# A change to a kernel

A Trainium2 kernel in raw Bass. Each change is traced through the code before it is run; then its result is given, and at the end why.

## The inputs

From the reference program:

~~~python
kernel_name = 'mk_seq_postln_d1_jaxref_r4_817bd3'
~~~

The reference program's inputs, by name, type and shape:

~~~text
L0_attn_x: float32 [4, 2048, 256]
L0_attn_in_proj_w: float32 [1024, 256]
L0_attn_in_proj_b: float32 [1024]
L0_attn_conv_w: float32 [512, 4]
L0_attn_conv_b: float32 [512]
L0_attn_A_log: float32 [16, 512]
L0_attn_D: float32 [512]
L0_attn_x_proj_w: float32 [96, 512]
L0_attn_dt_proj_w: float32 [512, 64]
L0_attn_dt_proj_b: float32 [512]
L0_attn_out_proj_w: float32 [256, 512]
L0_attn_out_proj_b: float32 [256]
L0_ffn_gate_w: float32 [256, 16]
L0_ffn_gate_b: float32 [16]
L0_ffn_shared_wg: float32 [256, 128]
L0_ffn_shared_wu: float32 [256, 128]
L0_ffn_shared_wd: float32 [128, 256]
L0_ffn_experts_wg: float32 [16, 256, 128]
L0_ffn_experts_wu: float32 [16, 256, 128]
L0_ffn_experts_wd: float32 [16, 128, 256]
~~~

## The kernel

This version passes the check below. Parts that the changes do not touch are left out, as marked.

~~~python
from contextlib import ExitStack
import concourse.bass as bass
from concourse import mybir
F32 = mybir.dt.float32
BF16 = mybir.dt.bfloat16
U32 = mybir.dt.uint32
ALU = mybir.AluOpType
ACT = mybir.ActivationFunctionType
P = 128
T = 512
NB, L, DM = 4, 2048, 256
NW = L // T
UNITS = NB * NW
DI = 512
CH = DI // P
KT = DM // P
NS = 16
TAPS = 4
HALO = TAPS - 1
RANK = 64
TT = T // P
# ... lines 22 to 27 left out
FACTORS = len(LOG1P)
LOGS = 4 * FACTORS
NORM = 16
POOL_HC = (1, 3, 5, 8, 10, 12)
ITEMS = CH * NS
HS = 8
# ... lines 34 to 40 stand in the diff
def number(unit):
    return count(unit, 1, 0)
def loads(unit):
    j, k = unit
    return 16 * (k // 2 + 1) if isinstance(j, int) else j * 16 + 16 * (k // 2 + 1)
def later(unit, n=1):
    return (unit[0], unit[1] + n)
def batch(unit):
    j, k = unit
    if isinstance(j, int):
        return k % NB
    half = j % 2
    return half * 2 + k if k < 2 else half * (-2) + k
def wait(eng, sem, value):
    if not isinstance(value, int) or value > 0:
        eng.wait_ge(sem, value)
def mamba(nc, d):
    with ExitStack() as ctx:
        def sb(name, shape, dt=F32):
            return ctx.enter_context(nc.sbuf_tensor(name, shape, dt))
        def psum(name, shape):
            return ctx.enter_context(nc.psum_tensor(name, shape, F32))
        def sem(name):
# ... lines 64 to 72 stand in the diff
        d_skip = sb("d_skip", [P, CH])
# ... lines 74 to 83 stand in the diff
        dg_inv = sb("dg_inv", [P, CH, len(POOL_HC), P])
        dg_tap = sb("dg_tap", [P, CH, TAPS, P])
        dg_skip = sb("dg_skip", [P, CH, P])
        carry = sb("carry", [P, NB, CH, NS])
        halo = sb("halo", [P, NB, CH, HALO])
        x_t = sb("x_t", [P, 2, KT, T])
        x_tok = sb("x_tok", [P, TT, DM])
        x_in = sb("x_in", [P, CH, HALO + T])
        x_conv = sb("x_conv", [P, 2, CH, T])
        dt = sb("dt", [P, 2, CH, T])
        gate = sb("gate", [P, CH, T])
        poly = sb("poly", [P, 2, T])
# ... lines 96 to 114 stand in the diff
        x1_out = sem("x1_out")
        slots_zeroed = sem("slots_zeroed")
        ident_ready = sem("ident_ready")
        pick_ready = sem("pick_ready")
        zeroed = sem("zeroed")
        shifts_ready = sem("shifts_ready")
# ... lines 121 to 124 left out
        emptied = [sem(f"work_emptied{q}") for q in range(2)]
# ... lines 126 to 131 left out
        softplus_step = sem("softplus_step")
        high_ready = sem("high_ready")
        split_step = sem("split_step")
        dt_ready = sem("dt_ready")
        u_ready = sem("u_ready")
        a_ready = sem("a_ready")
# ... lines 138 to 144 stand in the diff
        gated = sem("gated")
        norm_step = sem("norm_step")
        std_ready = sem("std_ready")
        NP, NV = CH * len(POOL_HC), CH * (NS - len(POOL_HC))
        def on_pool(m):
            return m % NS in POOL_HC
        def pool_before(m):
            return sum(on_pool(k) for k in range(m))
        def vector_before(m):
            return m - pool_before(m)
        PARTS = {"x": 2, "o": 4, "c": 4, "dl": 4, "bc": 4}
# ... lines 156 to 164 stand in the diff
        class Plan:
            def __init__(self, kinds, offset, per=0):
                self.tiles = [t for t, _ in PLACE if t[0] in kinds or t in kinds]
                self.offset, self.per = offset, per
            def parts_at(self, m):
                return [(t, m - WHERE[t]) for t in self.tiles if 0 <= m - WHERE[t] < parts_of(t)]
            def whole_at(self, m):
                return [t for t in self.tiles if m - WHERE[t] == parts_of(t) - 1]
            def has(self, tile):
                return tile in self.tiles
            def bank(self, tile):
                return (self.offset + self.tiles.index(tile)) % 2
# ... lines 177 to 190 stand in the diff
            for t in tiles:
                most[plan.bank(t)] = t
            for bank, t in most.items():
                eng.wait_ge(emptied[bank], plan.before(t, unit) + 1)
        def hc_wait(eng, unit, m):
            if on_pool(m):
# ... lines 197 to 211 stand in the diff
                unit_program((j, 1), inner)
                unit_program((j, 2), inner)
            unit_program((0, UNITS - 1), last)
        WEIGHTS = ["w_in", "w_x", "w_dt", "w_out", "b_out", "b_in", "taps", "b_conv", "d_skip", "b_dt", "a_log"]
        holders = dict(w_in=w_in, w_x=w_x, w_dt=w_dt, w_out=w_out, b_out=b_out, b_in=b_in, taps=taps,
                       b_conv=b_conv, d_skip=d_skip, b_dt=b_dt, a_log=a_log)
# ... lines 218 to 222 left out
        def _(sp):
# ... lines 224 to 228 left out
            def unit_program(u, plan):
                nq = (u[1] + 1) % 2
                if plan is second:
                    sp.wait_ge(zeroed, 6)
                sp.dma_start(d["x_slots"][:, bass.ds(number(u) * ZERO, ZERO)],
                             zeros[:].unsqueeze(1).to_broadcast([P, ZERO, DM])).then_inc(slots_zeroed, 16)
                if plan is not last:
                    if plan is not second:
                        prev = later(u, -1)
                        sp.wait_ge(emptied[inner.bank("z3")], inner.before("z3", prev) + 1)
                    sp.dma_start(x_t[:, nq], d["x_t"][number(later(u))]).then_inc(x_t_in[nq], 16)
                if plan is not second:
                    sp.wait_ge(norm_step, count(u, NORM, 0))
                    sp.dma_start(d["x1"][number(later(u, -1))], x_tok[:]).then_inc(x1_out, 16)
# ... lines 243 to 245 left out
            sp.wait_ge(norm_step, NORM * UNITS)
            sp.dma_start(d["x1"][UNITS - 1], x_tok[:]).then_inc(x1_out, 16)
            sp.wait_ge(x1_out, 16 * UNITS)
            sp.wait_ge(slots_zeroed, 16 * UNITS)
        @block.gpsimd
# ... lines 251 to 260 stand in the diff
            nc.gpsimd.affine_select(out=ident[:], in_=ident[:], compare_op=ALU.not_equal, fill=1.0, base=0,
                                    pattern=[[-1, P]], channel_multiplier=1).then_inc(ident_ready, 1)
            for n, row in enumerate((0, 64, 96)):
                wait(pool, pick_ready, n)
                nc.gpsimd.affine_select(out=pick[:], in_=pick[:], compare_op=ALU.not_equal, fill=1.0, base=-row,
                                        pattern=[[-1, 2 * NS]], channel_multiplier=1).then_inc(pick_ready, 1)
            def make_u(u, m):
                c, s = divmod(m, NS)
                if m == 0:
                    pool.wait_ge(x_conv_ready, count(u, 2, 2))
                if c == 0:
# ... lines 272 to 287 stand in the diff
                nc.gpsimd.tensor_tensor(dt[:, nq, c], dt[:, nq, c], poly[:, c % 2], ALU.add).then_inc(dt_ready, 1)
            def unit_program(u, plan):
                for m in range(ITEMS):
                    nu, nm = after(u, m, LEAD)
                    if not (plan is last and m + LEAD >= ITEMS):
                        make_u(nu, nm)
                    pu, pm = before(u, m, 1)
                    if on_pool(pm) and not (plan is second and m == 0):
                        make_hc(pu, pm)
                    if plan is not last and m in ADD_RELU_AT:
                        add_relu(u, ADD_RELU_AT.index(m))
                    if plan is not second and m == 3:
                        add_relu(later(u, -1), CH - 1)
# ... lines 301 to 305 left out
        @block.scalar
        def _(act):
            act.wait_ge(weights_in, ALL_WEIGHTS)
            nc.scalar.activation(a_mat[:], a_log[:], ACT.Exp).then_inc(a_exp, 1)
            def make_a(u, m):
# ... lines 311 to 318 stand in the diff
                bank = plan.bank(t)
                kind = t[0]
                if t in ("dl", "bc"):
                    act.wait_ge(filled[bank], plan.before(t, u) + 1)
                    if t == "dl":
# ... lines 324 to 330 stand in the diff
                    act.wait_ge(filled[bank], plan.before(t, u) + 1)
# ... lines 332 to 341 stand in the diff
                    nc.scalar.activation(x_in[:, c, HALO:], work[:, bank], ACT.Identity,
                                         bias=b_in[:, c:c + 1]).then_inc(emptied[bank], 1)
                elif kind == "c":
                    act.wait_ge(filled[bank], plan.before(t, u) + 1)
                    if c == 0:
                        wait(act, u_ready, count(u, ITEMS, 0))
                    nc.scalar.activation(x_conv[:, nq, c], work[:, bank], ACT.Identity,
                                         bias=b_conv[:, c:c + 1]).then_inc(emptied[bank], 1)
                elif kind == "z":
                    act.wait_ge(filled[bank], plan.before(t, u) + 1)
                    wait(act, gated, count(u if c == CH - 1 else n, CH, c + 1 - CH))
                    nc.scalar.activation(gate[:, c], work[:, bank], ACT.Identity,
                                         bias=b_in[:, CH + c:CH + c + 1]).then_inc(emptied[bank], 1)
                elif kind == "d":
                    act.wait_ge(filled[bank], plan.before(t, u) + 1)
                    if c == 0:
                        wait(act, a_ready, count(u, ITEMS, 0))
                        act.wait_ge(halo_moved, count(n, 2, 2))
                    nc.scalar.activation(x_arg[:, c], work[:, bank], ACT.Abs, bias=b_dt[:, c:c + 1]).then_inc(abs_done, 1)
                    nc.scalar.activation(dt[:, nq, c], work[:, bank], ACT.Relu,
                                         bias=b_dt[:, c:c + 1]).then_inc(emptied[bank], 1)
            def exp_neg(u, c):
                n = later(u)
                act.wait_ge(abs_done, count(n, CH, c + 1))
                nc.scalar.activation(x_arg[:, c], x_arg[:, c], ACT.Exp, scale=-1.0).then_inc(exp_neg_ready, 1)
            def squared(u, f):
                n = later(u)
                c, k = divmod(f, FACTORS)
                act.wait_ge(exp_neg_ready, count(n, CH, c + 1))
                wait(act, softplus_step, count(n, LOGS, f - 1))
                nc.scalar.activation(square[:, f % 2], x_arg[:, c], ACT.Square, scale=ROOT_SCALE,
# ... lines 373 to 379 stand in the diff
                    if t[0] != "o":
                        tile(u, plan, t)
                if plan.has("c0") and m in (26, 32):
                    half = (m - 26) // 6 * 2
                    emptied_all(act, plan, u, [f"c{c}" for c in (half, half + 1)])
                    two = x_conv[:, nq, half:half + 2]
                    nc.scalar.activation(two, two, ACT.Silu).then_inc(x_conv_ready, 1)
                if m == 18 and plan.has("o0"):
                    root(later(u, -1))
                if plan.has("d0"):
                    if 44 <= m < 44 + CH:
                        exp_neg(u, m - 44)
                    if 46 <= m < 46 + LOGS:
                        squared(u, m - 46)
                if m == 56 and plan.has("z0"):
                    emptied_all(act, plan, u, ["z0", "z1"])
                    nc.scalar.activation(gate[:, 0:2], gate[:, 0:2], ACT.Silu).then_inc(gate_ready, 1)
                if m == 60:
                    news = [z for z in ("z2", "z3") if plan.has(z)]
                    emptied_all(act, plan, u, news)
                    two = gate[:, int(news[0][1]):int(news[-1][1]) + 1]
# ... lines 401 to 414 stand in the diff
        @block.tensor
        def _(pe):
# ... lines 417 to 430 stand in the diff
                    wait(pe, gated, count(u, CH, c - 1))
                    if c == 0:
                        pe.wait_ge(x_conv_ready, count(u, 2, 2))
                    nc.tensor.matmul(y_ps[:, c % 2], dg_skip[:, c], x_conv[:, u[1] % 2, c], start=True, stop=False)
                hc_wait(pe, u, m)
                by = dg_inv[:, c, POOL_HC.index(s)] if on_pool(m) else ident[:]
                nc.tensor.matmul(y_ps[:, c % 2], by, hc[:, m % HCS], start=False,
                                 stop=(s == NS - 1)).then_inc(summed, 1)
            def tile(u, plan, t, part):
                n, q, nq = later(u), u[1] % 2, (u[1] + 1) % 2
                bank = plan.bank(t)
                if part == 0:
                    wait(pe, emptied[bank], plan.before(t, u))
                out = work[:, bank]
# ... lines 445 to 451 stand in the diff
                    m, k = int(t[1]), part
                    mm = nc.tensor.matmul(out, w_in[:, k, m * P:(m + 1) * P], x_t[:, nq, k], start=(k == 0), stop=(k == KT - 1))
                elif t[0] == "z":
                    m = int(t[1]) + CH
                    src = q if t == "z3" else nq
                    for k in range(KT):
                        mm = nc.tensor.matmul(out, w_in[:, k, m * P:(m + 1) * P], x_t[:, src, k], start=(k == 0), stop=(k == KT - 1))
                elif t[0] == "c":
                    c, k = int(t[1]), part
                    if k == 0:
                        pe.wait_ge(halo_moved, count(n, 2, 1))
                        emptied_all(pe, plan, u, [f"x{c}"])
                    mm = nc.tensor.matmul(out, dg_tap[:, c, k], x_in[:, c, k:k + T], start=(k == 0), stop=(k == TAPS - 1))
                elif t == "dl":
# ... lines 466 to 468 left out
                    mm = nc.tensor.matmul(work[0:RANK, bank], w_x[:, c, 0:RANK], x_conv[:, nq, c], start=(c == 0), stop=(c == CH - 1))
                elif t == "bc":
                    c = part
                    mm = nc.tensor.matmul(out, w_x[:, c, RANK:], x_conv[:, nq, c], start=(c == 0), stop=(c == CH - 1))
                elif t[0] == "d":
                    c = int(t[1])
                    emptied_all(pe, plan, u, ["dl"])
                    mm = nc.tensor.matmul(out, w_dt[:, c * P:(c + 1) * P], dt_low, start=True, stop=True)
                elif t[0] == "o":
                    if part == 0:
                        pe.wait_ge(gated, count(u, CH, 0))
                    tt, rest_of_it = divmod(part, 2)
                    tok = (2 * int(t[1]) + tt) * P
                    o = work[:, bank, tt * DM:(tt + 1) * DM]
                    if not rest_of_it:
                        nc.tensor.matmul(o, ones[:], b_out[:], start=True, stop=False)
                    for c in (range(1, CH) if rest_of_it else (0,)):
                        mm = nc.tensor.matmul(o, y_gated[:, c, tok:tok + P], w_out[:, c], start=False, stop=(c == CH - 1))
                if part == parts_of(t) - 1:
                    mm.then_inc(filled[bank], 1)
            def weave(u, plan, m):
                for t, part in plan.parts_at(m):
# ... lines 491 to 506 stand in the diff
            for t in ("o0", "o1"):
                for part in range(parts_of(t)):
                    tile((0, UNITS), final, t, part)
        @block.vector
        def _(dve):
            dve.wait_ge(weights_in, ALL_WEIGHTS)
            dve.wait_ge(ident_ready, 1)
            for c in range(CH):
                for k in range(TAPS):
                    nc.vector.tensor_scalar(dg_tap[:, c, k], ident[:], taps[:, c, k:k + 1], None, ALU.mult)
                nc.vector.tensor_scalar(dg_skip[:, c], ident[:], d_skip[:, c:c + 1], None, ALU.mult)
            dve.wait_ge(a_exp, 1)
            nc.vector.tensor_scalar(a_big[:], a_mat[:], 1e-6, None, ALU.is_ge).then_inc(a_inv_step, 1)
            dve.wait_ge(a_inv_step, 1)
            nc.vector.scalar_tensor_tensor(out=a_inv[:], in0=a_mat[:], scalar=-1.0, in1=a_big[:], op0=ALU.mult,
                                           op1=ALU.mult).then_inc(a_inv_step, 1)
            dve.wait_ge(a_inv_step, 2)
            nc.vector.scalar_tensor_tensor(out=a_inv[:], in0=a_inv[:], scalar=1.0, in1=a_big[:], op0=ALU.add,
                                           op1=ALU.subtract).then_inc(a_inv_step, 1)
            dve.wait_ge(a_inv_step, 3)
            nc.vector.reciprocal(a_inv[:], a_inv[:]).then_inc(a_inv_step, 1)
            dve.wait_ge(a_inv_step, 4)
            nc.vector.tensor_scalar(a_mat[:], a_mat[:], -1.0, None, ALU.mult).then_inc(a_inv_step, 1)
            for c in range(CH):
# ... lines 531 to 559 stand in the diff
                dve.wait_ge(gate_ready, count(u, 2, (1, 1, 2, 4)[c]))
                nc.vector.tensor_tensor(y_gated[:, c], y_ps[:, c % 2], gate[:, c], ALU.mult).then_inc(gated, 1)
            def halo_in(n):
                wait(dve, halo_moved, count(n, 2, 0))
                nc.vector.tensor_scalar(x_in[:, :, 0:HALO], halo[:, batch(n)], 1.0, None, ALU.mult).then_inc(halo_moved, 1)
            def halo_out(u, plan):
                emptied_all(dve, plan, u, [f"x{c}" for c in range(CH)])
                dve.wait_ge(halo_moved, count(later(u), 2, 1))
                nc.vector.tensor_scalar(halo[:, batch(later(u))], x_in[:, :, T:], 1.0, None, ALU.mult).then_inc(halo_moved, 1)
            def norm_so_far(pu, n):
                dve.wait_ge(norm_step, count(pu, NORM, n))
            def norm_sums(u, plan, t):
                k, bank, pu = int(t[1]), plan.bank(t), later(u, -1)
                if k == 0:
                    dve.wait_ge(x_tok_in, count(pu, 16, 16))
                dve.wait_ge(filled[bank], plan.before(t, u) + 1)
                two = x_tok[:, 2 * k:2 * k + 2]
                nc.vector.tensor_tensor(two, work[:, bank].rearrange("p (a b) -> p a b", a=2), two,
                                        ALU.add).then_inc(emptied[bank], 1)
                dve.wait_ge(emptied[bank], plan.before(t, u) + 1)
                for tt in (2 * k, 2 * k + 1):
                    nc.vector.bn_stats(stats[:, tt], x_tok[:, tt]).then_inc(norm_step, 1)
                norm_so_far(pu, 5 * k + 2)
                nc.vector.memset(spread[:, 2 * k:2 * k + 2], EPS).then_inc(norm_step, 1)
                for tt in (2 * k, 2 * k + 1):
# ... lines 585 to 594 stand in the diff
                    nc.vector.tensor_scalar(row, row, mean_var[:, tt, 0:1], spread[:, tt:tt + 1], ALU.subtract,
                                            ALU.mult).then_inc(norm_step, 1)
            def split(u, plan):
# ... lines 598 to 608 stand in the diff
                dve.wait_ge(square_ready, count(n, LOGS, f + 1))
                if k == 0:
                    wait(dve, dt_ready, count(n, CH, c - 1))
                    if c == 0:
                        dve.wait_ge(split_step, count(n, 2, 2))
                    if c == 1:
                        emptied_all(dve, plan, u, ["d3"])
                else:
                    dve.wait_ge(softplus_step, count(n, LOGS, f))
                nc.vector.scalar_tensor_tensor(out=poly[:, c % 2], in0=square[:, f % 2], scalar=LOG1P[k][1],
                                               in1=x_arg[:, c] if k == 0 else poly[:, c % 2], op0=ALU.add,
                                               op1=ALU.mult).then_inc(softplus_step, 1)
            GATED_AT = {20: 0, 36: 1, 52: 2}
            def weave(u, plan, m):
                if plan.has("x0"):
                    if m == 5:
                        halo_in(later(u))
                    if m == 11:
                        halo_out(u, plan)
                    if m == 44:
                        split(u, plan)
                    if m >= ITEMS - LOGS:
                        softplus(u, plan, m - (ITEMS - LOGS))
                if m == 4 and plan in (inner, last):
                    make_gated(later(u, -1), CH - 1)
                if m in GATED_AT and plan is not first:
                    make_gated(u, GATED_AT[m])
                if plan.has("o0"):
                    if m in (12, 16):
                        norm_sums(u, plan, f"o{(m - 12) // 4}")
                    if m == 22:
                        normalise(later(u, -1))
            def unit_program(u, plan):
                for m in range(ITEMS):
                    scan(u, m)
# ... lines 644 to 662 stand in the diff
            normalise((0, UNITS - 1))
GROUP = 4
ROWS = UNITS * T
TILES = ROWS // P
SLOT_TILES = 2 * TILES + NE
# ... lines 668 to 683 left out
def moe(nc, d):
    with ExitStack() as ctx:
        def sb(name, shape, dt=F32):
            return ctx.enter_context(nc.sbuf_tensor(name, shape, dt))
        def sem(name):
            return ctx.enter_context(nc.semaphore(name))
# ... lines 690 to 713 left out
        slot = sb("slot", [P, 2, TILES], U32)
        mean_var = sb("moe_mean_var", [P, 2, TT, 2])
        stats = sb("moe_stats", [P, 2, TT, 6])
        spread = sb("moe_spread", [P, 2, TT])
        silu = chosen[:, 0].rearrange("p a b -> p (a b)").rearrange("p (a b) -> p a b", a=2)
        hidden = chosen[:, 1].rearrange("p a b -> p (a b)").rearrange("p (a b) -> p a b", a=2)
        def room(first, units):
# ... lines 721 to 780 left out
        def tiles(eng, program):
# ... lines 782 to 792 left out
        def _(sp):
# ... lines 794 to 802 left out
            for q in range(4):
                sp.wait_ge(scattered[q], UNITS // 4 * 16 * 2 * TT)
# ... lines 805 to 829 left out
        def _(pool):
# ... lines 831 to 845 left out
            for t in range(TILES):
                i, tt = divmod(t, TT)
                if tt == 0:
                    wait(pool, scattered[i % 4], 16 * 2 * TT * (i // 4))
# ... lines 850 to 855 left out
            for t in range(TILES):
                i, tt = divmod(t, TT)
                if tt == 0 and i >= NG:
                    pool.wait_ge(mixed, (i - NG + 1) * 2 * TT)
                for r in range(2):
                    nc.gpsimd.indirect_dma_start(
                        gathered[:, i % NG, tt, r], None, d["y_rows"],
                        bass.IndirectOffsetOnAxis(slot[:, r, t:t + 1], 0)).then_inc(gathered_in[i % NG], 16)
        MADE = 8
        @block.scalar
        def _(act):
            def add_bias(i):
                act.wait_ge(logits_t_made, i + 1)
                wait(act, logits_ready, i - 1)
# ... lines 870 to 879 left out
            for i in range(UNITS):
                act.wait_ge(up_ready, i + 1)
                act.wait_ge(step, SLOTS_AT)
                wait(act, hidden_ready, i - 1)
# ... lines 884 to 899 left out
            for i in range(UNITS):
                act.wait_ge(norm, i * MOE_NORM + 2 * TT + 2)
                nc.scalar.activation(spread[:, i % 2], spread[:, i % 2], ACT.Sqrt).then_inc(std, 1)
        @block.tensor
        def _(pe):
            pe.wait_ge(made, MADE)
            pe.wait_ge(router_in, 32)
            def turn(i):
                pe.wait_ge(x1_in[i % 4], 16 * (i // 4 + 1))
                wait(pe, x1_t_act, i - 1)
                wait(pe, x1_t_dve, i - 1)
# ... lines 911 to 915 left out
            def logits(i):
                pe.wait_ge(x1_t_act, i + 1)
                pe.wait_ge(x1_t_dve, i + 1)
                wait(pe, logits_t_ready, i - 1)
# ... lines 920 to 943 left out
            def down(i):
                pe.wait_ge(hidden_ready, i + 1)
                wait(pe, blended, i)
# ... lines 947 to 949 left out
            for i in range(UNITS):
                wait(pe, hidden_ready, i - 1)
# ... lines 952 to 983 left out
            def down_slots(r, c, k, e):
# ... lines 985 to 987 left out
                nc.tensor.matmul(y_ps[:, c % 2, 0:DM], e_hidden_t[:, c % 2], w_down[:, e], start=True, stop=True).then_inc(y_made, 1)
# ... lines 989 to 1018 left out
        def _(dve):
# ... lines 1020 to 1084 left out
            def blend_shared(i):
                dve.wait_ge(down_ready, i + 1)
                dve.wait_ge(scattered[i % 4], 16 * 2 * TT * (i // 4 + 1))
                V.scalar_tensor_tensor(out=acc[:, i], in0=acc[:, i], scalar=2.0, in1=d_ps, op0=ALU.mult,
                                       op1=ALU.add).then_inc(blended, 1)
            for i in range(UNITS):
                dve.wait_ge(silu_ready, i + 1)
                dve.wait_ge(up_ready, i + 1)
                wait(dve, down_ready, i - 1)
                V.tensor_tensor(hidden[:, i % 2], silu[:, i % 2], u_ps[:, i % 2], ALU.mult).then_inc(hidden_ready, 1)
# ... lines 1095 to 1097 left out
            def take_turned(r, c, k):
# ... lines 1099 to 1101 left out
                V.tensor_copy(xt[:, c % 4], xt_ps[:, c % 2, 0:DM]).then_inc(xt_ready, 1)
            def gate_hidden(r, c, k):
# ... lines 1104 to 1106 left out
                V.tensor_tensor(e_hidden[:, c % 2], e_silu[:, c % 2], gu_ps[:, c % 2, IF:2 * IF], ALU.mult).then_inc(e_hidden_ready, 1)
            def take_y(r, c, k):
# ... lines 1109 to 1112 left out
                V.tensor_copy(y_slots[:, group, c % GROUP], y_ps[:, c % 2, 0:DM]).then_inc(y_ready, 1)
# ... lines 1114 to 1126 left out
            def stage5(i):
                q = i % 2
                at = i * MOE_NORM
                dve.wait_ge(gathered_in[i % NG], 16 * 2 * TT * (i // NG + 1))
                for r in range(2):
                    wait(dve, mixed, i * 2 * TT + r * TT)
                    for tt in range(TT):
                        V.scalar_tensor_tensor(out=acc[:, i, tt], in0=gathered[:, i % NG, tt, r],
                                               scalar=best[:, r, i * TT + tt:i * TT + tt + 1], in1=acc[:, i, tt],
                                               op0=ALU.mult, op1=ALU.add).then_inc(mixed, 1)
                dve.wait_ge(mixed, (i + 1) * 2 * TT)
                for tt in range(TT):
                    V.bn_stats(stats[:, q, tt], acc[:, i, tt]).then_inc(norm, 1)
                dve.wait_ge(norm, at + TT)
                V.memset(spread[:, q], EPS).then_inc(norm, 1)
                for tt in range(TT):
                    V.bn_aggr(mean_var[:, q, tt], stats[:, q, tt]).then_inc(norm, 1)
                dve.wait_ge(norm, at + 2 * TT + 1)
                V.tensor_tensor(spread[:, q], spread[:, q], mean_var[:, q, :, 1], ALU.add).then_inc(norm, 1)
                dve.wait_ge(std, i + 1)
                V.reciprocal(spread[:, q], spread[:, q]).then_inc(norm, 1)
                dve.wait_ge(norm, at + 2 * TT + 3)
                for tt in range(TT):
                    row = acc[:, i, tt]
                    V.tensor_scalar(row, row, mean_var[:, q, tt, 0:1], spread[:, q, tt:tt + 1], ALU.subtract,
                                    ALU.mult).then_inc(norm, 1)
# ... lines 1153 to 1195 left out
~~~

## The check

Each version is built for the chip and then run in the instruction-level simulator with its race detector on. The run must end, and the outputs must be finite and agree with the reference within bounds. A version can fail by a data race, a semaphore race, a deadlock, NaN or inf, wrong values, a read of memory that it has not written, or a refusal by the build. The simulator fills memory that was never written with NaN and refuses most reads of bytes that still belong to an earlier tile. The race detector takes semaphore waits and drains, with what follows from them, as order. Queue order serves between TensorE's matmuls and transposes, except in the row-tile case below; on another engine it does not order a compute instruction's write after an earlier compute instruction's read, whatever the distance. It also counts as data races, when nothing orders them, two engines on one PSUM bank and 32-partition quadrant, reads included; two matmuls from different row tiles of one tiling mode into one bank and quadrant; and two Pool instructions in which different Q7 cores both read or both write the same 16 partitions, the cores being counted from each operand's start partition. A wait on an engine's compute instruction covers its earlier compute instructions. Most reads of SBUF or PSUM bytes last written under another tensor's name are refused, padding included.

## Change 1, to the kernel above

~~~diff
--- before.py
+++ after.py
@@ -34,7 +34,8 @@
 HCS = 4
 LAG = 3
 LEAD = 4
-QUAD = 2
+LATE_FROM = 13
+A_AHEAD = 3
 def count(unit, per, add):
     j, k = unit
     return per * k + add if isinstance(j, int) and j == 0 else j * (2 * per) + (per * k + add)
@@ -64,9 +65,11 @@
             return ctx.enter_context(nc.semaphore(name))
         w_in = sb("w_in", [P, KT, 2 * DI])
         w_x = sb("w_x", [P, CH, RANK + P])
-        w_dt = sb("w_dt", [RANK, DI])
+        dt_out = sb("dt_out", [RANK + 1, DI])
+        w_dt = dt_out[0:RANK]
+        b_out = dt_out[RANK:, 0:DM]
+        ones = dt_out[RANK:, DM:DM + P]
         w_out = sb("w_out", [P, CH, DM])
-        b_out = sb("b_out", [1, DM])
         b_in = sb("b_in", [P, 2 * CH])
         taps = sb("taps", [P, CH, TAPS])
         b_conv = sb("b_conv", [P, CH])
@@ -74,10 +77,9 @@
         b_dt = sb("b_dt", [P, CH])
         a_log = sb("a_log", [P, CH, NS])
         a_mat = sb("a_mat", [P, CH, NS])
-        a_big = sb("a_big", [P, CH, NS])
+        a_big = a_log
         a_inv = sb("a_inv", [P, CH, NS])
         ident = sb("ident", [P, P])
-        ones = sb("ones", [1, P])
         zeros = sb("zeros", [P, DM])
         shifts = sb("shifts", [P, FACTORS])
         pick = sb("pick", [P, 2 * NS], BF16)
@@ -96,19 +98,20 @@
         square = sb("square", [P, 2, T])
         rest = poly[:, 0]
         dt_low = poly[0:RANK, 1]
-        parts = sb("parts", [P, 2, T], BF16)
+        parts = sb("parts", [P, T], BF16)
         y_gated = sb("y_gated", [P, CH, T])
-        stats = sb("stats", [P, TT, 6])
-        mean_var = sb("mean_var", [P, TT, 2])
-        spread = sb("spread", [P, TT])
+        room = a_log[:].rearrange("p c s -> p (c s)")
+        stats = room[:, 0:TT * 6].rearrange("p (t k) -> p t k", t=TT)
+        mean_var = room[:, TT * 6:TT * 8].rearrange("p (t k) -> p t k", t=TT)
+        spread = room[:, TT * 8:TT * 9]
         h = sb("h", [P, HS, T])
         hc = sb("hc", [P, HCS, T])
         b_rep = sb("b_rep", [P, NS, T])
-        c_rep = sb("c_rep", [P, len(POOL_HC), T])
+        c_rep = sb("c_rep", [P, NS, T])
         y_ps = psum("y_ps", [P, 2, T])
-        a_ps = psum("a_ps", [P, 2, T])
+        a_ps = psum("a_ps", [P, 3, T])
         work = psum("work", [P, 2, T])
-        c_ps = psum("c_ps", [P, 2, T])
+        h_ps = psum("h_ps", [P, T])
         weights_in = sem("weights_in")
         x_t_in = [sem(f"x_t_in{q}") for q in range(2)]
         x_tok_in = sem("x_tok_in")
@@ -138,7 +141,6 @@
         b_ready = sem("b_ready")
         scanned = sem("scanned")
         summed = sem("summed")
-        c_ready = sem("c_ready")
         hc_vector = sem("hc_vector")
         hc_pool = sem("hc_pool")
         carried = sem("carried")
@@ -156,9 +158,11 @@
         last_chunk = ITEMS - NS
         PLACE = [("x0", 0), ("x1", 2), ("x2", 4), ("x3", 6), ("o0", 8), ("o1", 12), ("c0", 16), ("c1", 20),
                  ("c2", 24), ("c3", 28), ("dl", 35), ("bc", 39), ("d0", 43), ("d1", 44), ("d2", 45), ("d3", 46)]
+        LATE_C = [f"C{s}" for s in range(LATE_FROM, NS)]
+        PLACE = sorted(PLACE + [(t, 1 + 2 * k) for k, t in enumerate(LATE_C)], key=lambda t: t[1])
         PLACE += sorted([("z3", 47), ("z0", 50), ("z1", 54), ("z2", 58)] +
                         [(f"B{s}", last_chunk + s) for s in range(NS)] +
-                        [(f"C{s}", last_chunk + 3 + s) for s in POOL_HC], key=lambda t: t[1])
+                        [(f"C{s}", last_chunk + 3 + s) for s in range(LATE_FROM)], key=lambda t: t[1])
         WHERE = dict(PLACE)
         def parts_of(t):
             return PARTS.get(t if t in ("dl", "bc") else t[0], 1)
@@ -177,14 +181,17 @@
             def before(self, tile, unit):
                 n = (self.offset + self.tiles.index(tile)) // 2
                 return count(unit, self.per // 2, n) if self.per else n
-        PREP = ["x", "c", "dl", "bc", "d", "B", "C", "z0", "z1", "z2"]
-        FIRST = len(Plan(PREP, 0).tiles)
-        INNER = FIRST + 3
+        PREP = ["x", "c", "dl", "bc", "d", "B", "z0", "z1", "z2"] + [f"C{s}" for s in range(LATE_FROM)]
+        OWN = ["z3", "o"] + LATE_C
+        FIRST = len(Plan(PREP + LATE_C, 0).tiles)
+        INNER = len(Plan(PREP + OWN, 0).tiles)
+        AHEAD = FIRST - len(LATE_C) - 2
         first = Plan(PREP, 0)
+        extra = Plan(LATE_C, len(first.tiles))
         second = Plan(PREP + ["z3"], FIRST)
-        inner = Plan(PREP + ["z3", "o"], FIRST - 2, INNER)
-        last = Plan(["z3", "o"], FIRST - 2 + INNER * (UNITS - 1))
-        final = Plan(["o"], FIRST + 1 + INNER * (UNITS - 1))
+        inner = Plan(PREP + OWN, AHEAD, INNER)
+        last = Plan(OWN, AHEAD + INNER * (UNITS - 1))
+        final = Plan(["o"], last.offset + len(last.tiles))
         assert INNER % 2 == 0
         def emptied_all(eng, plan, unit, tiles):
             most = {}
@@ -197,15 +204,21 @@
                 eng.wait_ge(hc_pool, count(unit, NP, pool_before(m) + 1))
             else:
                 eng.wait_ge(hc_vector, count(unit, NV, vector_before(m) + 1))
+        def a_bank(m):
+            return m % 3 if m < ITEMS - 1 else (m - 2) % 3
+        def a_since(m):
+            return next(n for n in range(1, 6) if a_bank((m - n) % ITEMS) == a_bank(m))
         def before(unit, m, n):
             return (unit, m - n) if m >= n else (later(unit, -1), m - n + ITEMS)
         def after(unit, m, n):
             return (unit, m + n) if m + n < ITEMS else (later(unit), m + n - ITEMS)
         def row_ready(eng, unit, tile):
             if isinstance(unit[0], int) and unit[1] == 0:
-                emptied_all(eng, first, (0, -1), [tile])
+                emptied_all(eng, extra if tile in LATE_C else first, (0, -1), [tile])
+            elif tile not in LATE_C:
+                emptied_all(eng, inner, later(unit, -1), [tile])
             else:
-                emptied_all(eng, inner, later(unit, -1), [tile])
+                emptied_all(eng, last if isinstance(unit[0], int) else inner, unit, [tile])
         def whole(eng, unit_program):
             unit_program((0, 0), second)
             with eng.Fori(0, (UNITS - 2) // 2) as j:
@@ -251,10 +264,11 @@
         def _(pool):
             nc.gpsimd.memset(ident[:], 0.0).then_inc(zeroed, 1)
             nc.gpsimd.memset(pick[:], 0.0).then_inc(zeroed, 1)
-            nc.gpsimd.memset(ones[:], 1.0).then_inc(zeroed, 1)
             nc.gpsimd.memset(carry[:], 0.0).then_inc(zeroed, 1)
             nc.gpsimd.memset(halo[:], 0.0).then_inc(zeroed, 1)
             nc.gpsimd.memset(zeros[:], 0.0).then_inc(zeroed, 1)
+            pool.wait_ge(zeroed, 5)
+            nc.gpsimd.memset(ones, 1.0).then_inc(zeroed, 1)
             pool.wait_ge(zeroed, 6)
             for k, (shift, _) in enumerate(LOG1P):
                 nc.gpsimd.memset(shifts[:, k:k + 1], shift).then_inc(shifts_ready, 1)
@@ -272,16 +286,19 @@
                     row_ready(pool, u, f"B{s}")
                 if u[1] > 0 or m >= HS:
                     ou, om = before(u, m, HS)
-                    hc_wait(pool, ou, om)
-                    pool.wait_ge(carried, count(ou, ITEMS // QUAD, om // QUAD + 1))
+                    if on_pool(om):
+                        hc_wait(pool, ou, om)
+                    else:
+                        pool.wait_ge(scanned, count(ou, ITEMS, om + 1))
+                    if on_pool(om):
+                        pool.wait_ge(carried, count(ou, ITEMS, om + 1))
                 nc.gpsimd.tensor_tensor(h[:, m % HS], x_conv[:, u[1] % 2, c], b_rep[:, s], ALU.mult).then_inc(u_ready, 1)
             def make_hc(u, m):
-                n = POOL_HC.index(m % NS)
                 pool.wait_ge(scanned, count(u, ITEMS, m + 1))
                 if m < NS:
                     row_ready(pool, u, f"C{m}")
                 wait(pool, summed, count(u, ITEMS, m - HCS + 1))
-                nc.gpsimd.tensor_tensor(hc[:, m % HCS], h[:, m % HS], c_rep[:, n], ALU.mult).then_inc(hc_pool, 1)
+                nc.gpsimd.tensor_tensor(hc[:, m % HCS], h[:, m % HS], c_rep[:, m % NS], ALU.mult).then_inc(hc_pool, 1)
             def add_relu(u, c):
                 n, nq = later(u), (u[1] + 1) % 2
                 pool.wait_ge(softplus_step, count(n, LOGS, (c + 1) * FACTORS))
@@ -311,8 +328,10 @@
                 c, s = divmod(m, NS)
                 if s == 0:
                     act.wait_ge(dt_ready, count(u, CH, c + 1))
-                wait(act, scanned, count(u, ITEMS, m - 1))
-                nc.scalar.activation(a_ps[:, m % 2], dt[:, u[1] % 2, c], ACT.Exp,
+                if u[1] > 0 or a_since(m) <= m:
+                    ou, om = before(u, m, a_since(m))
+                    act.wait_ge(scanned, count(ou, ITEMS, om + 1))
+                nc.scalar.activation(a_ps[:, a_bank(m)], dt[:, u[1] % 2, c], ACT.Exp,
                                      scale=a_mat[:, c, s:s + 1]).then_inc(a_ready, 1)
             def tile(u, plan, t):
                 n, nq = later(u), (u[1] + 1) % 2
@@ -324,7 +343,7 @@
                         wait(act, dt_ready, count(n, CH, 0))
                         nc.scalar.activation(dt_low, work[0:RANK, bank], ACT.Copy).then_inc(emptied[bank], 1)
                     else:
-                        nc.scalar.activation(parts[:, nq], work[:, bank], ACT.Copy).then_inc(high_ready, 1)
+                        nc.scalar.activation(parts[:], work[:, bank], ACT.Copy).then_inc(high_ready, 1)
                     return
                 c = int(t[1:])
                 if kind == "B":
@@ -332,10 +351,10 @@
                     wait(act, u_ready, count(n, ITEMS, c + 1 - NS))
                     nc.scalar.activation(b_rep[:, c], work[:, bank], ACT.Copy).then_inc(emptied[bank], 1)
                 elif kind == "C":
-                    k = POOL_HC.index(c)
                     act.wait_ge(filled[bank], plan.before(t, u) + 1)
-                    wait(act, hc_pool, count(n, NP, k + 1 - len(POOL_HC)))
-                    nc.scalar.activation(c_rep[:, k], work[:, bank], ACT.Copy).then_inc(emptied[bank], 1)
+                    if plan not in (first, extra):
+                        hc_wait(act, later(u, -1) if t in LATE_C else u, last_chunk + c)
+                    nc.scalar.activation(c_rep[:, c], work[:, bank], ACT.Copy).then_inc(emptied[bank], 1)
                 elif kind == "x":
                     act.wait_ge(filled[bank], plan.before(t, u) + 1)
                     wait(act, softplus_step, count(n, LOGS, 0))
@@ -373,7 +392,7 @@
                                      bias=shifts[:, k:k + 1]).then_inc(square_ready, 1)
             def root(pu):
                 act.wait_ge(norm_step, count(pu, NORM, 11))
-                nc.scalar.activation(spread[:], spread[:], ACT.Sqrt).then_inc(std_ready, 1)
+                nc.scalar.activation(spread, spread, ACT.Sqrt).then_inc(std_ready, 1)
             def weave(u, plan, m):
                 n, nq = later(u), (u[1] + 1) % 2
                 for t in plan.whole_at(m):
@@ -401,14 +420,16 @@
                     nc.scalar.activation(two, two, ACT.Silu).then_inc(gate_ready, 2 if plan is last else 1)
             def unit_program(u, plan):
                 for m in range(ITEMS):
-                    nu, nm = after(u, m, 2)
-                    if not (plan is last and m + 2 >= ITEMS):
+                    nu, nm = after(u, m, A_AHEAD)
+                    if not (plan is last and m + A_AHEAD >= ITEMS):
                         make_a(nu, nm)
                     weave(u, plan, m)
             for m in range(ITEMS):
                 weave((0, -1), first, m)
+            for m in range(2 * len(LATE_C)):
+                weave((0, -1), extra, m)
             act.wait_ge(a_inv_step, 5)
-            for m in range(2):
+            for m in range(A_AHEAD):
                 make_a((0, 0), m)
             whole(act, unit_program)
             root((0, UNITS - 1))
@@ -417,14 +438,8 @@
             pe.wait_ge(weights_in, ALL_WEIGHTS)
             pe.wait_ge(diags_ready, 1)
             pe.wait_ge(pick_ready, 3)
-            def replicate(dst, q, row):
-                return nc.tensor.matmul(dst, pick[:, row:row + 1].to_broadcast([P, P]), parts[:, q], start=True, stop=True)
-            def make_c(u, m):
-                n = vector_before(m)
-                if m < NS:
-                    pe.wait_ge(split_step, count(u, 2, 2))
-                wait(pe, hc_vector, count(u, NV, n - 1))
-                replicate(c_ps[:, n % 2], u[1] % 2, NS + m % NS).then_inc(c_ready, 1)
+            def replicate(dst, row):
+                return nc.tensor.matmul(dst, pick[:, row:row + 1].to_broadcast([P, P]), parts[:], start=True, stop=True)
             def add_item(u, m):
                 c, s = divmod(m, NS)
                 if s == 0:
@@ -445,7 +460,7 @@
                 if t[0] in "BC":
                     if t == "B0":
                         pe.wait_ge(split_step, count(n, 2, 2))
-                    mm = replicate(out, nq, int(t[1:]) + (NS if t[0] == "C" else 0))
+                    mm = replicate(out, int(t[1:]) + (NS if t[0] == "C" else 0))
                 elif t[0] == "x":
                     if t == "x0" and part == 0:
                         pe.wait_ge(x_t_in[nq], loads(n))
@@ -491,16 +506,14 @@
                     tile(u, plan, t, part)
             def unit_program(u, plan):
                 for m in range(ITEMS):
-                    nu, nm = after(u, m, 1)
-                    if not on_pool(nm) and not (plan is last and m == ITEMS - 1):
-                        make_c(nu, nm)
                     pu, pm = before(u, m, LAG)
                     if not (plan is second and m < LAG):
                         add_item(pu, pm)
                     weave(u, plan, m)
             for m in range(ITEMS):
                 weave((0, -1), first, m)
-            make_c((0, 0), 0)
+            for m in range(2 * len(LATE_C)):
+                weave((0, -1), extra, m)
             whole(pe, unit_program)
             for m in range(ITEMS - LAG, ITEMS):
                 add_item((0, UNITS - 1), m)
@@ -531,29 +544,38 @@
                 for n, s in enumerate(POOL_HC):
                     one = nc.vector.tensor_scalar(dg_inv[:, c, n], ident[:], a_inv[:, c, s:s + 1], None, ALU.mult)
             one.then_inc(diags_ready, 1)
+            def h_of(m):
+                return h[:, m % HS] if on_pool(m) else h_ps[:]
+            def vector_item_before(u, m):
+                n = next(n for n in range(1, NS) if not on_pool((m - n) % ITEMS))
+                return before(u, m, n)
             def make_b(u, m):
                 dve.wait_ge(a_ready, count(u, ITEMS, m + 1))
                 dve.wait_ge(u_ready, count(u, ITEMS, m + 1))
-                nc.vector.scalar_tensor_tensor(out=h[:, m % HS], in0=a_ps[:, m % 2], scalar=1.0, in1=h[:, m % HS],
+                nc.vector.scalar_tensor_tensor(out=h[:, m % HS], in0=a_ps[:, a_bank(m)], scalar=1.0, in1=h[:, m % HS],
                                                op0=ALU.subtract, op1=ALU.mult).then_inc(b_ready, 1)
             def scan(u, m):
                 c, s = divmod(m, NS)
                 dve.wait_ge(b_ready, count(u, ITEMS, m + 1))
-                nc.vector.tensor_tensor_scan(h[:, m % HS], a_ps[:, m % 2], h[:, m % HS],
+                if not on_pool(m) and (u[1] > 0 or m > 0):
+                    pu, pm = vector_item_before(u, m)
+                    dve.wait_ge(hc_vector, count(pu, NV, vector_before(pm) + 1))
+                    dve.wait_ge(carried, count(pu, ITEMS, pm + 1))
+                nc.vector.tensor_tensor_scan(h_of(m), a_ps[:, a_bank(m)], h[:, m % HS],
                                              carry[:, batch(u), c, s:s + 1], ALU.mult, ALU.add).then_inc(scanned, 1)
-            def save_carry(u, g):
-                c, s = divmod(g * QUAD, NS)
-                slot = g * QUAD % HS
-                dve.wait_ge(scanned, count(u, ITEMS, g * QUAD + QUAD))
-                nc.vector.tensor_scalar(carry[:, batch(u), c, s:s + QUAD], h[:, slot:slot + QUAD, T - 1], 1.0, None,
+            def save_carry(u, m):
+                c, s = divmod(m, NS)
+                dve.wait_ge(scanned, count(u, ITEMS, m + 1))
+                nc.vector.tensor_scalar(carry[:, batch(u), c, s:s + 1], h_of(m)[:, T - 1:T], 1.0, None,
                                         ALU.mult).then_inc(carried, 1)
             def make_hc(u, m):
-                dve.wait_ge(c_ready, count(u, NV, vector_before(m) + 1))
+                if m < NS:
+                    row_ready(dve, u, f"C{m}")
                 dve.wait_ge(scanned, count(u, ITEMS, m + 1))
                 wait(dve, summed, count(u, ITEMS, m - HCS + 1))
                 c, s = divmod(m, NS)
-                nc.vector.scalar_tensor_tensor(out=hc[:, m % HCS], in0=h[:, m % HS], scalar=a_inv[:, c, s:s + 1],
-                                               in1=c_ps[:, vector_before(m) % 2], op0=ALU.mult,
+                nc.vector.scalar_tensor_tensor(out=hc[:, m % HCS], in0=h_ps[:], scalar=a_inv[:, c, s:s + 1],
+                                               in1=c_rep[:, s], op0=ALU.mult,
                                                op1=ALU.mult).then_inc(hc_vector, 1)
             def make_gated(u, c):
                 dve.wait_ge(summed, count(u, ITEMS, (c + 1) * NS))
@@ -585,10 +607,10 @@
                     nc.vector.bn_aggr(mean_var[:, tt], stats[:, tt]).then_inc(norm_step, 1)
                 if k == 1:
                     norm_so_far(pu, 10)
-                    nc.vector.tensor_tensor(spread[:], spread[:], mean_var[:, :, 1], ALU.add).then_inc(norm_step, 1)
+                    nc.vector.tensor_tensor(spread, spread, mean_var[:, :, 1], ALU.add).then_inc(norm_step, 1)
             def normalise(pu):
                 dve.wait_ge(std_ready, count(pu, 1, 1))
-                nc.vector.reciprocal(spread[:], spread[:]).then_inc(norm_step, 1)
+                nc.vector.reciprocal(spread, spread).then_inc(norm_step, 1)
                 norm_so_far(pu, 12)
                 for tt in range(TT):
                     row = x_tok[:, tt]
@@ -598,11 +620,11 @@
                 n, nq, bank = later(u), (u[1] + 1) % 2, plan.bank("bc")
                 dve.wait_ge(high_ready, count(n, 1, 1))
                 wait(dve, dt_ready, count(n, CH, 0))
-                nc.vector.tensor_tensor(rest[64:], work[64:, bank], parts[64:, nq], ALU.subtract).then_inc(emptied[bank], 1)
+                nc.vector.tensor_tensor(rest[64:], work[64:, bank], parts[64:], ALU.subtract).then_inc(emptied[bank], 1)
                 dve.wait_ge(emptied[bank], plan.before("bc", u) + 1)
-                nc.vector.tensor_copy(parts[64:, nq], rest[64:]).then_inc(split_step, 1)
+                nc.vector.tensor_copy(parts[64:], rest[64:]).then_inc(split_step, 1)
                 dve.wait_ge(split_step, count(n, 2, 1))
-                nc.vector.tensor_tensor(parts[96:, nq], rest[96:], parts[96:, nq], ALU.subtract).then_inc(split_step, 1)
+                nc.vector.tensor_tensor(parts[96:], rest[96:], parts[96:], ALU.subtract).then_inc(split_step, 1)
             def softplus(u, plan, f):
                 n = later(u)
                 c, k = divmod(f, FACTORS)
@@ -644,19 +666,15 @@
                     nu, nm = after(u, m, 1)
                     if not (plan is last and m == ITEMS - 1):
                         make_b(nu, nm)
-                    pu, pm = before(u, m, 1)
-                    if not on_pool(pm) and not (plan is second and m == 0):
-                        make_hc(pu, pm)
-                    if m % QUAD == 0 and not (plan is second and m == 0):
-                        gu, gm = before(u, m, QUAD)
-                        save_carry(gu, gm // QUAD)
+                    if not on_pool(m):
+                        make_hc(u, m)
+                    save_carry(u, m)
                     weave(u, plan, m)
             dve.wait_ge(zeroed, 6)
             for m in range(ITEMS):
                 weave((0, -1), first, m)
             make_b((0, 0), 0)
             whole(dve, unit_program)
-            make_hc((0, UNITS - 1), ITEMS - 1)
             make_gated((0, UNITS - 1), CH - 1)
             for k in range(2):
                 norm_sums((0, UNITS), final, f"o{k}")
~~~

### Trace

1. Hunks in order.
- Constants: QUAD goes; LATE_FROM=13 and A_AHEAD=3 come.
- Weights: `w_dt`, `b_out`, `ones` become slices of `dt_out` [65, 512]; `a_big` is `a_log`.
- Buffers: `parts` has one copy; `stats`, `mean_var`, `spread` sit in `a_log`; `c_rep` has 16 rows; `a_ps` 3 banks; `h_ps` 1 bank; `c_ps` and `c_ready` go.
- Plans: C13..C15 at slots 1, 3, 5 of their own unit; C0..C12 at 51..63 of the unit before; new offsets and `extra`.
- Helpers: `a_bank`, `a_since`, `row_ready`.
- Pool: memset order, `make_u` waits, `c_rep` index.
- Scalar: `make_a` three ahead, C evacuation waits.
- PE: `make_c` removed, `extra` woven.
- Vector: scan of non-Pool items into `h_ps`, carry saved per item, `make_hc` in the same slot.

2. Space. PSUM: 2+3+2+1 = 8 banks, exactly all. SBUF bytes per partition: w_in 8192, w_x 3072, dt_out 2048, w_out 4096, small vectors 912, ident 512, zeros 1024, pick 64, shifts about 16, dg_inv 12288, dg_tap 8192, dg_skip 2048, carry 1024, halo 192, x_t 8192, x_tok 4096, x_in 8240, x_conv 16384, dt 16384, gate 8192, poly 4096, square 4096, parts 1024, y_gated 8192, h 16384, hc 8192, b_rep 32768, c_rep 32768. The sum is 212688. The limit is about 212,800, so about 100 bytes remain; rounding the small tensors to 32 bytes adds about 80. `x_arg` is not declared in a printed line; its waits on `halo_moved` fit a view of `x_in`. The sum fits, barely.

3. Is `dt_out` legal and written? w_dt occupies partitions 0..63; b_out and ones are at partition 64, columns 0..255 and 256..383. `matmul(o, ones[:], b_out[:])` has both operands at partition 64, an allowed row start. The other matmuls of that group use all 128 rows, which is another tiling mode; the K=64 `d` matmul shares a work bank only across an `emptied` wait. Pool writes ones after `wait_ge(zeroed, 5)`, and there are five earlier memsets: ident, pick, carry, halo, zeros. That wait separates the Q7 cores, since the start partition differs. PE's `pick_ready` 3 follows `zeroed` 6. Closed.

4. `a_log` reuse. Vector writes `a_big` after `wait_ge(a_exp, 1)`, so ACT has read a_log. The last read of a_big ends at `a_inv_step` 3, which is waited. Stats use 24+8+4 = 36 of 64 floats, under the same tensor name. Each `spread` memset is behind `norm_so_far`, which covers the previous unit.

5. Plan counts. PREP has 4+4+2+4+16+3+13 = 46 tiles, OWN has 6, INNER = 52, even. FIRST = 49, AHEAD = 44. `second` has 47 tiles, so unit 1 starts at 96 = 44+52. `inner` asked about unit 0 for B0 has five additional earlier tiles, cancelled by AHEAD = FIRST-5. `last` has six tiles and `final` follows them. Issue order agrees: x0 part 1 precedes C13 at slot 1, C14 follows x1 at slot 3, C15 follows x2 at slot 5. Counts hold.

6. Can the single `parts` be overwritten early? It is read by B0..B15 (48..63), C0..C12 (51..63), then C13..C15 at 1, 3, 5 of the next unit. The next write is ACT's `parts[:]` at slot 42, after `filled` for "bc", a later PE instruction than C15. A wait on an engine's compute instruction covers its earlier compute instructions. The split on Vector follows `high_ready`. B0 waits `split_step`, which also covers the late rows.

7. `c_rep`. ACT's write of C0..C12 in unit u waits `hc_wait` on item 48+c of u; the late rows wait on the unit before. Items 13..15 are all Vector items. First and extra writes have no earlier reader. Readers call `row_ready` for m<16: unit 0 uses first/extra, (j,1) late uses inner of that unit, (0,15) late uses last. C15 is emptied at slot 5 and needed at 15.

8. `a_ps` banks: items 60, 61, 62, 63, 0, 1, 2 use 0, 1, 2, 1, 0, 1, 2. `a_since` gives 63→2, 0→4, 1→2, 2→4, otherwise 3. In unit 0, items 0..2 have a_since of 4, 2, 4, all above m, so they skip; item 3 waits for scan 0. Every rewrite waits `scanned` of the last user, and `make_b` precedes that scan. ACT and Vector never share a bank unordered.

9. Does three-ahead deadlock? The tight place is ACT slot 62: next item 1 waits scan 63. Vector reaches scan 63 after slot 62, which needs a 63 (ACT slot 60, waiting scan 61) and, for make_hc(62), `summed` 59, that is add_item(58) at PE slot 61. PE gets there after weave 60, whose B12 needs B11 emptied at ACT slot 59. Pool makes hc 58 in slot 59 and u 63 in slot 59. No link returns to ACT slot 62. Next unit: x0 and C13 need B15 and C12 emptied at ACT slot 63, which waits scan 62 and Pool hc 60. PE slot 0 runs add_item(61) before its weave, so Vector slot 1 gets `summed`. The values of ADD_RELU_AT are left out; `dt_ready` chunk 0 is now needed at ACT slot 61, while its softplus steps end well before that, and Pool's slots do not wait on later ACT slots.

10. `h_ps`. Scan takes in0 from PSUM, in1 from SBUF, and writes fp32 to PSUM: one PSUM input. make_hc takes h_ps from PSUM and c_rep from SBUF. The PSUM page of the Trainium skill permits one PSUM tensor input and 4-byte writes. Before overwriting, scan waits `hc_vector` and `carried` of the previous Vector item; for m=0 that is item 63 of the unit before, n=1. make_hc and save_carry read after `scanned`. Both were issued in an earlier slot, so no self-wait.

11. `h` slots. make_u for m over m-8: a Vector item needs only `scanned`, since its result left for h_ps; a Pool item waits its hc and `carried`. `carried` rises once per item, matching ITEMS. save_carry waits `scanned`, ordering the carry write after scan's read. A Pool item's scan reads a carry written four units back, behind earlier waits on `carried` in Vector's program.

12. The tail. The trailing make_hc is gone, since slot 63 now makes item 63; PE adds 61..63 afterwards, and make_gated waits `summed`. In the extra slots ACT's weave conditions on m do not fire below 6.

13. No fault was found. The riskiest access is the reuse of `h_ps` by every Vector scan, closed by `dve.wait_ge(hc_vector, ...)` and `dve.wait_ge(carried, ...)`; the remaining doubt is the thin SBUF margin. The forecast is a pass.

Verdict before the run: it passes the check (chance of passing: 86 in 100).

### Result

The version passed the check.

## Why change 1 passed

A near version read memory that it had not written, or went out of bounds:

~~~text
RuntimeError: Attempt to read data for sbuf tensor parts (id: 35) accessed memory that's uninitialized
~~~

From that version to this one:

~~~diff
--- before.py
+++ after.py
@@ -187,5 +187,6 @@
         INNER = len(Plan(PREP + OWN, 0).tiles)
         AHEAD = FIRST - len(LATE_C) - 2
-        first = Plan(PREP + LATE_C, 0)
+        first = Plan(PREP, 0)
+        extra = Plan(LATE_C, len(first.tiles))
         second = Plan(PREP + ["z3"], FIRST)
         inner = Plan(PREP + OWN, AHEAD, INNER)
@@ -214,5 +215,5 @@
         def row_ready(eng, unit, tile):
             if isinstance(unit[0], int) and unit[1] == 0:
-                emptied_all(eng, first, (0, -1), [tile])
+                emptied_all(eng, extra if tile in LATE_C else first, (0, -1), [tile])
             elif tile not in LATE_C:
                 emptied_all(eng, inner, later(unit, -1), [tile])
@@ -352,5 +353,5 @@
                 elif kind == "C":
                     act.wait_ge(filled[bank], plan.before(t, u) + 1)
-                    if plan is not first:
+                    if plan not in (first, extra):
                         hc_wait(act, later(u, -1) if t in LATE_C else u, last_chunk + c)
                     nc.scalar.activation(c_rep[:, c], work[:, bank], ACT.Copy).then_inc(emptied[bank], 1)
@@ -426,4 +427,6 @@
             for m in range(ITEMS):
                 weave((0, -1), first, m)
+            for m in range(2 * len(LATE_C)):
+                weave((0, -1), extra, m)
             act.wait_ge(a_inv_step, 5)
             for m in range(A_AHEAD):
@@ -510,4 +513,6 @@
             for m in range(ITEMS):
                 weave((0, -1), first, m)
+            for m in range(2 * len(LATE_C)):
+                weave((0, -1), extra, m)
             whole(pe, unit_program)
             for m in range(ITEMS - LAG, ITEMS):
~~~

The place most easily broken is the first C13 to C15. Their `PLACE` slots are 1, 3 and 5, while `parts` is first filled by ACT when "bc" is whole, at slot 42 of the first weave. In the near version `first = Plan(PREP + LATE_C, 0)` puts those tiles into that weave. There `replicate(out, int(t[1:]) + (NS if t[0] == "C" else 0))` reads `parts[:]` at slot 1, and only "B0" carries `split_step`, so nothing holds it back. The message names `parts` as uninitialized; the first such read is likely C13's.

The passing version keeps them apart with `extra = Plan(LATE_C, len(first.tiles))`, woven after all of `first`: PE has by then issued B0 behind `pe.wait_ge(split_step, count(n, 2, 2))`. The offset of 46 continues the bank counts, and 46 + 3 = 49 = FIRST, where `second` starts. `row_ready` asks `extra` for the late rows of unit 0, and `plan not in (first, extra)` drops a wait that has no earlier reader.

The rule is the check's refusal of unwritten memory, with the place in the code.

The trace in hindsight. The forecast was right. Step 6 decided it: "B0 waits `split_step`, which also covers the late rows" holds only because `extra` follows `first`, an order the step does not state for unit 0. For the first rows step 7 gives "First and extra writes have no earlier reader" and "unit 0 uses first/extra", neither of which says that `parts` is written by then. Step 5's counts recount correctly: 46, 6, 52, 49, 44 and 96. Step 2 rested on a guess about `x_arg`, which no printed line declares; step 9 rested on the left-out `ADD_RELU_AT`. The pass settles the doubts about SBUF room and deadlock for this build and simulator run; a chip was not run. One clause of step 9 is false: item 1 is in `POOL_HC`, so Vector slot 1 makes no hc and waits for no `summed`; the wait that add_item(61) serves is Pool's, in `make_hc` of item 1 at Pool slot 2. The slip does not change the verdict.

To carry over. When tiles move to an early slot of their own unit, check in the prologue that the buffer they read has been written before that slot, and that separately woven tiles keep the bank counts continuous.
